# A change to a kernel

A Trainium2 kernel in raw Bass. Each change is traced through the code before it is run; then its result is given, and at the end why.

## The inputs

The reference program's inputs, by name, type and shape:

~~~text
L0_attn_x: float32 [8, 512, 128]
L0_attn_w_qkv: float32 [384, 128]
L0_attn_w_out: float32 [128, 128]
L0_ffn_ln1_g: float32 [128]
L0_ffn_ln1_b: float32 [128]
L0_ffn_ln2_g: float32 [128]
L0_ffn_ln2_b: float32 [128]
L0_ffn_w_qkv: float32 [128, 384]
L0_ffn_w_o: float32 [128, 128]
L0_ffn_w_gate: float32 [128, 8]
L0_ffn_w1: float32 [8, 128, 512]
L0_ffn_b1: float32 [8, 512]
L0_ffn_w2: float32 [8, 512, 128]
L0_ffn_b2: float32 [8, 128]
~~~

## The kernel

This version passes the check below. Parts that the changes do not touch are left out, as marked.

~~~python
from contextlib import ExitStack
import numpy as np
import concourse.bass as bass
from concourse import mybir
F32 = mybir.dt.float32
BF16 = mybir.dt.bfloat16
U32 = mybir.dt.uint32
ALU = mybir.AluOpType
ACT = mybir.ActivationFunctionType
AX_X = mybir.AxisListType.X
P = 128
B, T, C = 8, 512, 128
NT = T // P
H, HD = 16, 8
# ... lines 15 to 19 left out
NEG = -3e38
LOCAL, CAUSAL = 0, 1
# ... lines 22 to 35 stand in the diff
}
STEPS = {layer: GROUPS * len(CHUNKS[layer]) for layer in CHUNKS}
# ... lines 38 to 57 stand in the diff
class Iteration:
    def __init__(self, pair, rep):
# ... lines 60 to 62 left out
    def exists(self, off):
        return 0 <= self.rep + off < UNITS
    def layer(self, off):
        return LOCAL if self.rep + off < B else CAUSAL
    def unit(self, off):
        return self.pair * 2 + (self.parity + off)
    def batch(self, off):
        return self.unit(off) - (0 if self.layer(off) == LOCAL else B)
    def slot(self, off):
        return (self.parity + off) % 2
    def same_parity_before(self, off):
        return self.pair + (self.parity + off) // 2
# ... lines 75 to 78 left out
    def jobs(self, step):
        return JOBS[self.layer_now].get(step, ())
    def banks_at(self, step):
        if not self.exists(1) or step not in MAX_STEPS[self.layer_now]:
            return range(0)
# ... lines 84 to 89 stand in the diff
        def sb(name, shape, dt=F32):
            return ctx.enter_context(nc.sbuf_tensor(name, shape, dt))
        def sem(name):
            return ctx.enter_context(nc.semaphore(name))
        tokens = sb("tokens", [P, B, NT, C])
        resid = sb("resid", [P, B, NT, C])
# ... lines 96 to 103 left out
        norms = sb("norms", [P, 4])
        ident = sb("ident", [P, P])
# ... lines 106 to 111 stand in the diff
        parts = [sb(f"parts_{s}", [P, PARTS, T], BF16) for s in "qk"]
        rest = [sb(f"rest_{s}", [P, T]) for s in "qk"]
        q_st = [sb(f"q_st{i}", [P, H, T], BF16) for i in range(2)]
        k_st = [sb(f"k_st{i}", [P, H, T], BF16) for i in range(2)]
        v_aug = [sb(f"v_aug{i}", [P, NT, H, VW]) for i in range(2)]
        row_max = [sb(f"row_max{i}", [P, NT, H]) for i in range(2)]
# ... lines 118 to 124 stand in the diff
        y = sb("y", [P, NT, C])
        moe_in = sb("moe_in", [P, NT, C])
        moe_in_t = sb("moe_in_t", [P, T])
        norm_sb = {kind: (sb(f"stats_{kind}", [P, NT, 6]), sb(f"mean_var_{kind}", [P, NT, 2]), sb(f"var_eps_{kind}", [P, NT]),
                          sb(f"rstd_{kind}", [P, NT])) for kind in ("x1", "h", "moe", "final")}
# ... lines 130 to 134 left out
        gap = sb("gap", [P, NT])
        gap_exp = sb("gap_exp", [P, NT])
# ... lines 137 to 149 left out
        max_ps = [bank(f"max_ps{i}") for i in range(2)]
        o_ps = [bank(f"o_ps{i}") for i in range(2)]
# ... lines 152 to 158 stand in the diff
        consts = sem("consts")
# ... lines 160 to 166 stand in the diff
        h_ready = sem("h_ready")
        xt_ps, xt_sb = sem("xt_ps"), sem("xt_sb")
        q_ps, k_ps = sem("q_ps"), sem("k_ps")
        part0 = [sem(f"part0_{s}") for s in "qk"]
        rest_ready = [sem(f"rest_{s}_ready") for s in "qk"]
# ... lines 172 to 178 stand in the diff
        hi_ready, lo_ready = sem("hi_ready"), sem("lo_ready")
        shift_in = [sem(f"shift_in{i}") for i in range(2)]
        scores_ready = sem("scores_ready")
        exp_done = sem("exp_done")
        masked = sem("masked")
        pv_done = sem("pv_done")
        o_copied = sem("o_copied")
        ot_ps, inv_ready, on_ready = sem("ot_ps"), sem("inv_ready"), sem("on_ready")
        ont_ps, ont_sb = sem("ont_ps"), sem("ont_sb")
        proj_ps, y_ready = sem("proj_ps"), sem("y_ready")
        LN = {}
        for kind in ("x1", "h", "moe", "final"):
            LN[kind] = [sem(f"ln_{kind}_{what}") for what in ("stats", "mean", "var", "rstd")]
        x1_ready = sem("x1_ready")
        sum_ready = sem("sum_ready")
        moe_in_ready = sem("moe_in_ready")
        xf_ps, xf_sb, xf_kept = sem("xf_ps"), sem("xf_sb"), sem("xf_kept")
        logits_ps, logits_sb = sem("logits_ps"), sem("logits_sb")
        routed = sem("routed")
        gap_exped = sem("gap_exped")
# ... lines 199 to 203 left out
        ROUTE = ("vals", "idx", "idf", "sum", "w0", "w1", "eq0", "eq1", "p0", "p1", "gates")
# ... lines 205 to 209 left out
        def chunks_before(it, off):
            return it.before(off, GROUP * STEPS[LOCAL], GROUP * STEPS[CAUSAL])
        def steps_before(it, off):
            return it.before(off, STEPS[LOCAL], STEPS[CAUSAL])
        def banks_before(it, off):
            return it.before(off, len(BANKS[LOCAL]), len(BANKS[CAUSAL]))
        dve_stands, pool_stands, sp_stands = sem("dve_stands"), sem("pool_stands"), sem("sp_stands")
# ... lines 217 to 230 left out
        def _(sp):
            def load_tokens(it, off):
# ... lines 233 to 271 stand in the diff
                sp.dma_start(out[b].rearrange("(t p) c -> p t c", p=P), result[:, :, :]).then_inc(result_out, 16)
            run_experts(sp, batch_row)
            sp.wait_ge(result_out, 16 * B)
# ... lines 275 to 280 stand in the diff
            nc.gpsimd.memset(mask_b[:, :, :], 0.0).then_inc(consts, 1)
            pool.wait_ge(consts, 2)
            for one in (ident, ident_b):
# ... lines 284 to 291 left out
            for stack in k_st:
                nc.gpsimd.memset(stack[:, :, :].rearrange("p h t -> p (h t)").bitcast(F32), 0.0).then_inc(pool_zeroed, 1)
            def root(kind, n):
                pool.wait_ge(LN[kind][2], n + 1)
                _, _, var_eps, rstd = norm_sb[kind]
                nc.gpsimd.tensor_tensor(rstd[:, :], var_eps[:, :], neg_half[:, :], ALU.pow).then_inc(LN[kind][3], 1)
# ... lines 298 to 303 stand in the diff
                        ahead = [col + P for _, _, n, col in chunk if it.layer_now == LOCAL and n > P]
                        for c in range(GROUP):
                            n = k * GROUP + c
                            pool.wait_ge(exp_done, chunks_before(it, 0) + n + 1)
                            pool.sem_inc(pool_stands, 1)
                            for columns, sign in ((own, 1), (ahead, -1)):
                                if not columns:
                                    continue
                                step = columns[-1] - columns[0] or P
# ... lines 313 to 317 left out
                                else:
                                    pattern = [[sign, P]]
# ... lines 320 to 336 stand in the diff
            def batch_row(b):
                root("final", b)
            run_experts(pool, batch_row)
        @block.scalar
        def _(act):
# ... lines 342 to 347 left out
            for i, v in enumerate((g1, b1, g2, b2)):
                act.dma_start(norms[:, i:i + 1], v.unsqueeze(1)).then_inc(attn_w, 16)
# ... lines 350 to 354 left out
            nc.scalar.activation(bias1_t[:, :], misc[1][:, C:C + E * FT], ACT.Copy).then_inc(setup_sb, 1)
            act.dma_start(w1_sb[:, :, :], w1.rearrange("e d f -> d e f")).then_inc(moe_w, 16)
            act.dma_start(w2_sb[:, :, :, :].rearrange("p e f c -> p (e f) c"),
                          w2.rearrange("e (f p) c -> p (e f) c", p=P)).then_inc(moe_w, 16)
            act.dma_start(bias2_sb[:, :], bias2).then_inc(moe_w, 16)
# ... lines 360 to 370 stand in the diff
                            n = k * GROUP + c
                            act.wait_ge(scores_ready, chunks_before(it, 0) + n + 1)
# ... lines 373 to 412 stand in the diff
                act.wait_ge(gate_t_ps, b + 1)
                act.wait_ge(bias2_ps, b)
                nc.scalar.activation(gate_t, misc[0][0:E, :], ACT.Copy).then_inc(gate_t_sb, 1)
                for e in range(E):
                    for f in range(FT):
# ... lines 418 to 423 left out
                        nc.scalar.activation(hidden[:, n % RING, :], hidden_ps[f][:, :], ACT.Gelu_apprx_tanh,
                                             bias=bias1_t[:, n:n + 1]).then_inc(hidden_ready, 1)
            run_experts(act, batch_row)
        @block.vector
        def _(dve):
# ... lines 429 to 435 left out
            def norm_stats(kind, n, source, ready):
                stats_done, mean_done, var_done, _ = LN[kind]
                stats, mean_var, var_eps, _ = norm_sb[kind]
                dve.wait_ge(ready, n)
                for t in range(NT):
                    last = nc.vector.bn_stats(stats[:, t, :], source[:, t, :])
                last.then_inc(stats_done, 1)
                dve.wait_ge(stats_done, n + 1)
                dve.sem_inc(dve_stands, 1)
                for t in range(NT):
                    last = nc.vector.bn_aggr(mean_var[:, t, :], stats[:, t, :])
                last.then_inc(mean_done, 1)
                dve.wait_ge(mean_done, n + 1)
                nc.vector.tensor_scalar(var_eps[:, :], mean_var[:, :, 1], EPS, None, ALU.add).then_inc(var_done, 1)
            def norm_apply(kind, n, source, target, ready):
                _, mean_var, _, rstd = norm_sb[kind]
                dve.wait_ge(LN[kind][3], n + 1)
                for t in range(NT):
                    last = nc.vector.tensor_scalar(target[:, t, :], source[:, t, :], mean_var[:, t, 0:1], rstd[:, t:t + 1],
                                                   ALU.subtract, ALU.mult)
# ... lines 456 to 462 stand in the diff
                dve.wait_ge(inv_ready, n + 1)
                dve.wait_ge(ont_ps, floor0(it.unit(-1)))
                nc.vector.tensor_tensor(o_norm[:, t, :].rearrange("p (h d) -> p h d", d=HD), o_view[:, :, 0:HD],
                                        inv_sum[:, :].unsqueeze(2).to_broadcast([P, H, HD]), ALU.mult).then_inc(on_ready, 1)
            def finish(it):
                dve.wait_ge(proj_ps, it.unit(0))
                b = it.batch(-1)
                proj = misc[1][:, :].rearrange("p (t c) -> p t c", c=C)
                if it.layer(-1) == LOCAL:
                    dve.wait_ge(tokens_in, 16)
                    dve.wait_ge(x1_ready, b)
                    nc.vector.tensor_tensor(y[:, :, :], proj, tokens[:, b, :, :], ALU.add).then_inc(y_ready, 1)
                    dve.wait_ge(y_ready, it.unit(0))
                    norm_stats("x1", b, y, x1_ready)
                else:
                    dve.wait_ge(x1_ready, B)
                    dve.wait_ge(moe_in_ready, b)
                    dve.wait_ge(sum_ready, b)
                    nc.vector.tensor_tensor(y[:, :, :], proj, resid[:, b, :, :], ALU.add).then_inc(y_ready, 1)
                    dve.wait_ge(y_ready, it.unit(0))
                    dve.wait_ge(h_ready, b + 1)
                    nc.vector.tensor_tensor(resid[:, b, :, :], y[:, :, :], resid[:, b, :, :], ALU.add).then_inc(sum_ready, 1)
                    norm_stats("moe", b, y, moe_in_ready)
# ... lines 486 to 492 left out
            def route(it):
                b = it.batch(-1)
                done = {name: b * len(ROUTE) + (i + 1) for i, name in enumerate(ROUTE)}
                dve.wait_ge(routed, b * len(ROUTE))
                dve.wait_ge(logits_ps, b + 1)
                nc.vector.tensor_copy(logits[:, :, :].rearrange("p t e -> p (t e)"), misc[1][:, 0:NT * E]).then_inc(logits_sb, 1)
                dve.wait_ge(logits_sb, b + 1)
                dve.sem_inc(dve_stands, 1)
                for t in range(NT):
                    last = nc.vector.max(top_val[:, t, :], logits[:, t, :])
                last.then_inc(routed, 1)
                dve.wait_ge(routed, done["vals"])
                dve.sem_inc(dve_stands, 1)
                for t in range(NT):
                    nc.vector.max_index(top_idx[:, t, :], top_val[:, t, :], logits[:, t, :])
# ... lines 508 to 513 stand in the diff
                nc.vector.reciprocal(top_w[:, 0, :], gap_sum[:, :]).then_inc(routed, 1)
                dve.wait_ge(routed, done["w0"])
                nc.vector.tensor_tensor(top_w[:, 1, :], gap_exp[:, :], top_w[:, 0, :], ALU.mult).then_inc(routed, 1)
                dve.wait_ge(routed, done["w1"])
                for r in range(TOP):
                    nc.vector.tensor_tensor(pick[:, r, :, :], expert_ids[:, :, :],
                                            top_idf[:, :, r:r + 1].to_broadcast([P, NT, E]), ALU.is_equal).then_inc(routed, 1)
                dve.wait_ge(routed, done["eq1"])
                for r in range(TOP):
                    nc.vector.tensor_tensor(pick[:, r, :, :], pick[:, r, :, :],
                                            top_w[:, r, :].unsqueeze(2).to_broadcast([P, NT, E]), ALU.mult).then_inc(routed, 1)
                dve.wait_ge(routed, done["p1"])
# ... lines 526 to 531 stand in the diff
                        dve.wait_ge(max_filled, banks_before(it, 1) + (n + 1))
                        dve.wait_ge(maxt_ps, floor0(it.unit(0)))
# ... lines 534 to 578 stand in the diff
                dve.wait_ge(gate_t_ps, b)
                nc.vector.tensor_copy(gate_now[:, :, :], gates[:, b, :, :]).then_inc(gate_now_ready, 1)
# ... lines 581 to 602 left out
        def _(pe):
            pe.wait_ge(consts, 3)
            pe.wait_ge(attn_w, ATTN_LOADS)
            for s in range(3):
                last = nc.tensor.transpose(misc[0][:, s * C:(s + 1) * C], y[:, s, :], ident[:, :])
# ... lines 608 to 613 stand in the diff
                types = len(CHUNKS[it.layer_now])
                h = (k // types) * GROUP + c
                p = it.slot(0)
                if n == 0:
                    pe.wait_ge(shift_in[p], (it.same_parity_before(0) + 1) * 32)
                pe.wait_ge(exp_done, floor0(chunks_before(it, 0) + (n - 1)))
# ... lines 620 to 622 left out
                last.then_inc(scores_ready, 1)
            def times_v(it, off, k):
                layer = it.layer(off)
                types = len(CHUNKS[layer])
                g, p = k // types, it.slot(off)
                pe.wait_ge(masked, chunks_before(it, off) + (k + 1) * GROUP)
                if k == 0:
                    pe.wait_ge(v_ready, it.unit(off + 1))
                if k % types == 0:
                    pe.wait_ge(o_copied, floor0(it.unit(off) * GROUPS + (g - 1)))
# ... lines 633 to 639 stand in the diff
            def max_bank(it, n):
# ... lines 641 to 649 stand in the diff
                                     k_st[p][:, h0 + m, first:first + keys], start=True, stop=False)
                    tiles = 2 if layer == LOCAL and i > 0 else 1
                    last = nc.tensor.matmul(max_ps[n % 2][:, (m + 1) * keys - tiles * P:(m + 1) * keys], ident_b[:, :],
                                            mask_b[:, 2 - tiles:2, :].rearrange("p n k -> p (n k)"), start=False, stop=True)
                last.then_inc(max_filled, 1)
            def side_jobs(it, k):
# ... lines 656 to 663 stand in the diff
                                                wq_sb[it.layer(1)][:, 2 * C:3 * C], start=True, stop=True)
                    last.then_inc(v_ps, 1)
                if it.exists(-1):
                    for t in range(NT):
# ... lines 668 to 683 stand in the diff
                    for t in range(NT):
                        last = nc.tensor.transpose(misc[0][:, t * P:(t + 1) * P], o_norm[:, t, :], ident[:, :])
                    last.then_inc(ont_ps, 1)
                if "out" in jobs and it.exists(-1):
                    pe.wait_ge(ont_sb, it.unit(0))
# ... lines 689 to 691 left out
                    last.then_inc(proj_ps, 1)
                if "xt" in jobs and it.exists(2):
                    p = it.slot(2)
                    if it.layer(2) == LOCAL:
# ... lines 696 to 713 stand in the diff
                    nc.tensor.matmul(misc[0][:, :], w[:, C:2 * C], x_t[:, :], start=True, stop=True).then_inc(k_ps, 1)
# ... lines 715 to 722 stand in the diff
                    if "route" in jobs:
                        pe.wait_ge(xf_sb, it.batch(0))
                        for t in range(NT):
                            last = nc.tensor.matmul(misc[1][:, t * E:(t + 1) * E], moe_in_t[:, t * P:(t + 1) * P], wg_sb[:, :],
                                                    start=True, stop=True)
# ... lines 728 to 737 stand in the diff
            def iteration(it):
# ... lines 739 to 820 left out
~~~

## The check

Each version is built for the chip and then run in the instruction-level simulator with its race detector on. The run must end, and the outputs must be finite and agree with the reference within bounds. A version can fail by a data race, a semaphore race, a deadlock, NaN or inf, wrong values, a read of memory that it has not written, or a refusal by the build. The simulator fills memory that was never written with NaN and refuses most reads of bytes that still belong to an earlier tile. The race detector takes semaphore waits and drains, with what follows from them, as order. Queue order serves between TensorE's matmuls and transposes, except in the row-tile case below; on another engine it does not order a compute instruction's write after an earlier compute instruction's read, whatever the distance. It also counts as data races, when nothing orders them, two engines on one PSUM bank and 32-partition quadrant, reads included; two matmuls from different row tiles of one tiling mode into one bank and quadrant; and two Pool instructions in which different Q7 cores both read or both write the same 16 partitions, the cores being counted from each operand's start partition. A wait on an engine's compute instruction covers its earlier compute instructions. Most reads of SBUF or PSUM bytes last written under another tensor's name are refused, padding included.

## Change 1, to the kernel above

~~~diff
--- before.py
+++ after.py
@@ -22,14 +22,15 @@
 UNITS = 2 * B
 GROUP = 4
 GROUPS = H // GROUP
-VW = 32
+VW = 16
+QUAD = 32
 Q_PARTS = (0, 0, 0, 1, 1, 2)
 K_PARTS = (0, 1, 2, 0, 1, 0)
 SLOTS = len(Q_PARTS)
 SHIFT_ROW = SLOTS * HD
 SHIFT_ROWS = 2
 PARTS = 3
-QK_DMAS = 2 * SLOTS + 1
+STACK_ROWS = SHIFT_ROW + SHIFT_ROWS
 CHUNKS = {
     LOCAL: (((0, 0, 256, 0), (1, 128, 256, 256)), ((2, 256, 256, 0), (3, 384, 128, 256))),
     CAUSAL: (((0, 0, 512, 0),), ((1, 128, 384, 0), (3, 384, 128, 384)), ((2, 256, 256, 0),)),
@@ -38,20 +39,20 @@
 RING = 2 * GROUP
 def max_banks(layer):
     out = []
-    for i in range(NT):
-        first = max(0, i - 1) * P if layer == LOCAL else 0
-        keys = (i + 1) * P - first
-        heads = T // keys
-        out += [(i, h, heads, first, keys) for h in range(0, H, heads)]
+    for g in range(GROUPS):
+        for i in range(NT):
+            first = max(0, i - 1) * P if layer == LOCAL else 0
+            keys = (i + 1) * P - first
+            heads = T // keys
+            out += [(i, h, heads, first, keys) for h in range(g * GROUP, (g + 1) * GROUP, heads)]
     return out
 BANKS = {layer: max_banks(layer) for layer in (LOCAL, CAUSAL)}
 JOBS = {
-    LOCAL: {1: ("v", "t0"), 2: ("t1", "t2", "t3", "h_stats"), 3: ("on", "h"), 4: ("out", "xt"), 5: ("qk", "norm"), 6: ("xf",),
-            7: ("shift", "route")},
-    CAUSAL: {1: ("v", "t0"), 2: ("t1", "t2", "t3", "h_stats"), 3: ("on", "h"), 4: ("out", "xt"), 5: ("qk", "norm"), 7: ("xf",),
-             8: ("route",), 10: ("shift",)},
+    LOCAL: {0: ("v",), 1: ("xt",), 2: ("qk",), 3: ("t0", "t1"), 4: ("t2", "t3"), 5: ("on",), 6: ("out", "shift")},
+    CAUSAL: {0: ("v",), 1: ("xt",), 2: ("qk",), 3: ("t0", "t1"), 4: ("t2", "t3"), 5: ("on",), 6: ("out",), 8: ("xf",),
+             9: ("route", "shift")},
 }
-MAX_STEPS = {LOCAL: range(2, 7), CAUSAL: range(2, 10)}
+MAX_STEPS = {LOCAL: range(0, 6), CAUSAL: range(0, 9)}
 SEGMENTS = [(-2, 0), (-1, 0), (0, 0), (1, 0), (2, 2), (6, 0), (7, 0), (8, 0), (9, 0), (10, 2), (14, 0), (15, 0), (16, 0)]
 def floor0(n):
     return max(0, n) if isinstance(n, int) else n
@@ -84,6 +85,8 @@
         n, steps = len(BANKS[self.layer(1)]), MAX_STEPS[self.layer_now]
         k = step - steps[0]
         return range(n * k // len(steps), n * (k + 1) // len(steps))
+    def after(self, step):
+        return self.jobs(step - 1)
 def build(nc, x, w_qkv1, w_out1, g1, b1, g2, b2, w_qkv2, w_o2, w_gate, w1, bias1, w2, bias2, out):
     ctx = ExitStack()
     with ctx:
@@ -106,6 +109,7 @@
         ident_b = sb("ident_b", [P, P], BF16)
         mask_b = sb("mask_b", [P, 2, P], BF16)
         ones_b = sb("ones_b", [SHIFT_ROWS, T], BF16)
+        zeros_b = sb("zeros_b", [SHIFT_ROWS, T], BF16)
         expert_ids = sb("expert_ids", [P, NT, E])
         h_in = [sb(f"h_in{i}", [P, NT, C]) for i in range(2)]
         x_t = sb("x_t", [P, T])
@@ -118,7 +122,7 @@
         shift_hi = sb("shift_hi", [H, T], BF16)
         shift_lo = sb("shift_lo", [H, T], BF16)
         probs = sb("probs", [P, RING, T])
-        o_t = sb("o_t", [P, GROUPS, T])
+        o_t = [sb(f"o_t{i}", [P, GROUPS, T]) for i in range(2)]
         inv_sum = sb("inv_sum", [P, H])
         o_norm = sb("o_norm", [P, NT, C])
         o_norm_t = sb("o_norm_t", [P, T])
@@ -152,7 +156,7 @@
         misc = [bank(f"misc{i}") for i in range(2)]
         hidden_ps = score_ps + max_ps
         y_ps = o_ps
-        scratch = nc.dram_tensor("parts_dram", (2, 2, PARTS, P, T), BF16, kind="Internal").ap()
+        scratch = nc.dram_tensor("parts_dram", (2, 2, STACK_ROWS, H, T), BF16, kind="Internal").ap()
         attn_w = sem("attn_w")
         moe_w = sem("moe_w")
         tokens_in = sem("tokens_in")
@@ -160,7 +164,8 @@
         zeroed = sem("zeroed")
         va_cleared = sem("va_cleared")
         pool_zeroed = sem("pool_zeroed")
-        ones_in = sem("ones_in")
+        shift_rows = sem("shift_rows")
+        o_cleared = sem("o_cleared")
         setup_ps = sem("setup_ps")
         setup_sb = sem("setup_sb")
         h_loaded = [sem(f"h_loaded{i}") for i in range(2)]
@@ -172,7 +177,7 @@
         part1 = [sem(f"part1_{s}") for s in "qk"]
         part2 = [sem(f"part2_{s}") for s in "qk"]
         stored = [sem(f"stored_{s}") for s in "qk"]
-        qk_loaded = [sem(f"qk_loaded{i}") for i in range(2)]
+        qk_loaded = [[sem(f"qk_loaded{i}_{g}") for g in range(GROUPS)] for i in range(2)]
         v_ps, v_ready = sem("v_ps"), sem("v_ready")
         max_filled, max_taken = sem("max_filled"), sem("max_taken")
         maxt_ps = sem("maxt_ps")
@@ -233,39 +238,54 @@
                 p = it.slot(off)
                 sp.wait_ge(xt_ps, floor0(it.unit(off - 1)))
                 sp.dma_start(h_in[p][:, :, :], x[it.batch(off)].rearrange("(t p) c -> p t c", p=P)).then_inc(h_loaded[p], 16)
+            def store_parts(it, off):
+                p = it.slot(off)
+                for side, which in ((0, Q_PARTS), (1, K_PARTS)):
+                    sp.wait_ge(part2[side], it.unit(off + 1))
+                    for g in range(GROUPS):
+                        sp.wait_ge(qk_loaded[p][g], floor0(it.same_parity_before(off) * 32))
+                    sp.sem_inc(sp_stands, 1)
+                    for s, part in enumerate(which):
+                        sp.dma_start(scratch[p, side, s * HD:(s + 1) * HD].rearrange("d h t -> h d t"),
+                                     parts[side][:, part, :]).then_inc(stored[side], 16)
+            def load_group(it, off, g):
+                p = it.slot(off)
+                for side in range(2):
+                    sp.wait_ge(stored[side], it.unit(off + 1) * (16 * SLOTS))
+                sp.sem_inc(sp_stands, 1)
+                if it.exists(off - 2):
+                    types = len(CHUNKS[it.layer(off - 2)])
+                    sp.wait_ge(scores_ready, chunks_before(it, off - 2) + (g + 1) * types * GROUP)
+                    sp.sem_inc(sp_stands, 1)
+                heads = slice(g * GROUP, (g + 1) * GROUP)
+                for side, stack in ((0, q_st[p]), (1, k_st[p])):
+                    sp.dma_start(stack[0:STACK_ROWS, heads, :], scratch[p, side, :, heads, :]).then_inc(qk_loaded[p][g], 16)
+            def write_shift(it, off):
+                p = it.slot(off)
+                sp.wait_ge(lo_ready, it.unit(off + 1))
+                for g in range(GROUPS):
+                    sp.wait_ge(qk_loaded[p][g], (it.same_parity_before(off) + 1) * 32)
+                sp.dma_start(q_st[p][SHIFT_ROW:SHIFT_ROW + 1, :, :], shift_hi[:, :]).then_inc(shift_in[p], 16)
+                sp.dma_start(q_st[p][SHIFT_ROW + 1:SHIFT_ROW + 2, :, :], shift_lo[:, :]).then_inc(shift_in[p], 16)
             def iteration(it):
                 if it.exists(2) and it.layer(2) == LOCAL:
                     load_tokens(it, 2)
+                if it.exists(2):
+                    store_parts(it, 2)
+                    for g in range(GROUPS - 1):
+                        load_group(it, 2, g)
                 if it.exists(1):
-                    p = it.slot(1)
-                    sp.wait_ge(stored[0], it.unit(2) * 16)
-                    sp.wait_ge(stored[1], it.unit(2) * 16)
-                    sp.sem_inc(sp_stands, 1)
-                    sp.wait_ge(scores_ready, floor0(chunks_before(it, 0)))
-                    for side, stack, which in ((0, q_st[p], Q_PARTS), (1, k_st[p], K_PARTS)):
-                        for s, part in enumerate(which):
-                            sp.dma_start(stack[s * HD:(s + 1) * HD, :, :],
-                                         scratch[p, side, part].rearrange("(h d) t -> d h t", d=HD)).then_inc(qk_loaded[p], 16)
-                    sp.dma_start(q_st[p][SHIFT_ROW:SHIFT_ROW + SHIFT_ROWS, :, :],
-                                 q_st[p][SHIFT_ROW + SHIFT_ROWS:SHIFT_ROW + 2 * SHIFT_ROWS, :, :]).then_inc(qk_loaded[p], 16)
+                    write_shift(it, 1)
                 if it.exists(2):
-                    p = it.slot(2)
-                    for side in range(2):
-                        sp.wait_ge(part2[side], it.unit(3))
-                        sp.wait_ge(qk_loaded[p], floor0(it.same_parity_before(2) * (16 * QK_DMAS)))
-                        sp.dma_start(scratch[p, side].rearrange("c r t -> r c t"), parts[side][:, :, :]).then_inc(stored[side], 16)
-                if it.exists(1):
-                    p = it.slot(1)
-                    sp.wait_ge(lo_ready, it.unit(2))
-                    sp.wait_ge(qk_loaded[p], (it.same_parity_before(1) + 1) * (16 * QK_DMAS))
-                    sp.dma_start(q_st[p][SHIFT_ROW:SHIFT_ROW + 1, :, :], shift_hi[:, :]).then_inc(shift_in[p], 16)
-                    sp.dma_start(q_st[p][SHIFT_ROW + 1:SHIFT_ROW + 2, :, :], shift_lo[:, :]).then_inc(shift_in[p], 16)
+                    load_group(it, 2, GROUPS - 1)
             sp.wait_ge(consts, 1)
+            for p in range(2):
+                for side, rows in ((0, zeros_b), (1, ones_b)):
+                    sp.dma_start(scratch[p, side, SHIFT_ROW:STACK_ROWS],
+                                 rows[:, :].unsqueeze(1).to_broadcast([SHIFT_ROWS, H, T])).then_inc(shift_rows, 16)
+            sp.wait_ge(shift_rows, 64)
             sp.wait_ge(zeroed, 2)
             sp.wait_ge(pool_zeroed, 2)
-            for p in range(2):
-                sp.dma_start(k_st[p][SHIFT_ROW:SHIFT_ROW + SHIFT_ROWS, :, :],
-                             ones_b[:, :].unsqueeze(1).to_broadcast([SHIFT_ROWS, H, T])).then_inc(ones_in, 16)
             run(sp, iteration)
             def batch_row(b):
                 sp.wait_ge(result_ready, b + 1)
@@ -275,6 +295,7 @@
         @block.gpsimd
         def _(pool):
             nc.gpsimd.memset(neg_half[:, :], -0.5)
+            nc.gpsimd.memset(zeros_b[:, :], 0.0)
             nc.gpsimd.memset(ones_b[:, :], 1.0).then_inc(consts, 1)
             nc.gpsimd.memset(ident[:, :], 0.0)
             nc.gpsimd.memset(ident_b[:, :], 0.0)
@@ -298,6 +319,11 @@
             def iteration(it):
                 types = len(CHUNKS[it.layer_now])
                 for k in range(it.steps):
+                    taken = it.after(k)
+                    if k == 0 and it.exists(2) and it.layer(2) == CAUSAL:
+                        root("h", it.batch(2))
+                    if "out" in taken and it.exists(-1):
+                        root("x1" if it.layer(-1) == LOCAL else "moe", it.batch(-1))
                     if it.exists(0):
                         chunk = CHUNKS[it.layer_now][k % types]
                         own = [col for _, _, _, col in chunk]
@@ -320,17 +346,12 @@
                                 last = nc.gpsimd.affine_select(out=view, in_=view, compare_op=ALU.is_ge, fill=0.0, base=0,
                                                                pattern=pattern, channel_multiplier=-sign)
                             last.then_inc(masked, 1)
-                    jobs = it.jobs(k)
-                    if "qk" in jobs and it.exists(2):
+                    if "qk" in it.after(k - 1) and it.exists(2):
                         for side in range(2):
                             pool.wait_ge(part1[side], it.unit(3))
                             nc.gpsimd.tensor_tensor(parts[side][:, 2, :], rest[side][:, :], parts[side][:, 1, :],
                                                     ALU.subtract).then_inc(part2[side], 1)
-                    if "h_stats" in jobs and it.exists(2) and it.layer(2) == CAUSAL:
-                        root("h", it.batch(2))
-                    if "out" in jobs and it.exists(-1):
-                        root("x1" if it.layer(-1) == LOCAL else "moe", it.batch(-1))
-                    if "xf" in jobs and it.exists(-1) and it.layer(-1) == CAUSAL:
+                    if "xf" in taken and it.exists(-1) and it.layer(-1) == CAUSAL:
                         pool.wait_ge(xf_sb, it.batch(0))
                         nc.gpsimd.tensor_copy(tokens_t[:, it.batch(-1), :], moe_in_t[:, :]).then_inc(xf_kept, 1)
             run(pool, iteration)
@@ -360,11 +381,46 @@
             def copy_o(it, off, g):
                 types = len(CHUNKS[it.layer(off)])
                 act.wait_ge(pv_done, steps_before(it, off) + (g + 1) * types)
-                act.wait_ge(ot_ps, floor0(it.unit(off) * NT))
-                nc.scalar.activation(o_t[:, g, :], o_ps[g % 2][:, :], ACT.Copy).then_inc(o_copied, 1)
+                act.wait_ge(ot_ps, floor0(it.unit(off - 1) * NT))
+                nc.scalar.activation(o_t[it.slot(off)][:, g, :], o_ps[g % 2][:, :], ACT.Copy).then_inc(o_copied, 1)
             def iteration(it):
                 types = len(CHUNKS[it.layer_now])
                 for k in range(it.steps):
+                    taken = it.after(k)
+                    if k == 1 and it.exists(-1):
+                        copy_o(it, -1, GROUPS - 1)
+                    if k > types and k % types == 1 and it.exists(0):
+                        copy_o(it, 0, k // types - 1)
+                    if "on" in taken and it.exists(-1):
+                        act.wait_ge(ont_ps, it.unit(0))
+                        act.wait_ge(proj_ps, floor0(it.unit(-1)))
+                        nc.scalar.activation(o_norm_t[:, :], misc[0][:, :], ACT.Copy).then_inc(ont_sb, 1)
+                    if "xt" in taken and it.exists(2):
+                        act.wait_ge(xt_ps, it.unit(3))
+                        act.wait_ge(v_ps, floor0(it.unit(2)))
+                        if it.layer(2) == LOCAL:
+                            nc.scalar.activation(x_t[:, :], misc[0][:, :], ACT.Copy).then_inc(xt_sb, 1)
+                        else:
+                            nc.scalar.activation(x_t[:, :], misc[0][:, :], ACT.Identity, scale=norms[:, 0:1],
+                                                 bias=norms[:, 1:2]).then_inc(xt_sb, 1)
+                    if "qk" in taken and it.exists(2):
+                        for side, filled, ps in ((0, q_ps, misc[1]), (1, k_ps, misc[0])):
+                            act.wait_ge(filled, it.unit(3))
+                            act.wait_ge(stored[side], floor0(it.unit(2) * (16 * SLOTS)))
+                            nc.scalar.activation(parts[side][:, 0, :], ps[:, :], ACT.Copy).then_inc(part0[side], 1)
+                    if "qk" in it.after(k - 1) and it.exists(2):
+                        for side in range(2):
+                            act.wait_ge(rest_ready[side], it.unit(3))
+                            nc.scalar.activation(parts[side][:, 1, :], rest[side][:, :], ACT.Copy).then_inc(part1[side], 1)
+                    if it.exists(-1) and it.layer(-1) == CAUSAL:
+                        if "xf" in taken:
+                            act.wait_ge(xf_ps, it.batch(0))
+                            act.wait_ge(xf_kept, floor0(it.batch(-1)))
+                            nc.scalar.activation(moe_in_t[:, :], misc[1][:, :], ACT.Identity, scale=norms[:, 2:3],
+                                                 bias=norms[:, 3:4]).then_inc(xf_sb, 1)
+                        if "route" in it.after(k - 1):
+                            act.wait_ge(routed, it.batch(-1) * len(ROUTE) + 2)
+                            nc.scalar.activation(gap_exp[:, :], gap[:, :], ACT.Exp).then_inc(gap_exped, 1)
                     if it.exists(0):
                         width = sum(n for _, _, n, _ in CHUNKS[it.layer_now][k % types])
                         for c in range(GROUP):
@@ -373,40 +429,6 @@
                             act.wait_ge(pv_done, floor0(steps_before(it, 0) + (k - 1)))
                             nc.scalar.activation(probs[:, n % RING, 0:width], score_ps[n % 2][:, 0:width], ACT.Exp,
                                                  scale=SCALE).then_inc(exp_done, 1)
-                    if k == 0 and it.exists(-1):
-                        copy_o(it, -1, GROUPS - 1)
-                    if k > 0 and k % types == 0 and it.exists(0):
-                        copy_o(it, 0, k // types - 1)
-                    jobs = it.jobs(k)
-                    if "on" in jobs and it.exists(-1):
-                        act.wait_ge(ont_ps, it.unit(0))
-                        act.wait_ge(proj_ps, floor0(it.unit(-1)))
-                        nc.scalar.activation(o_norm_t[:, :], misc[0][:, :], ACT.Copy).then_inc(ont_sb, 1)
-                    if "xt" in jobs and it.exists(2):
-                        act.wait_ge(xt_ps, it.unit(3))
-                        act.wait_ge(v_ps, floor0(it.unit(2)))
-                        if it.layer(2) == LOCAL:
-                            nc.scalar.activation(x_t[:, :], misc[0][:, :], ACT.Copy).then_inc(xt_sb, 1)
-                        else:
-                            nc.scalar.activation(x_t[:, :], misc[0][:, :], ACT.Identity, scale=norms[:, 0:1],
-                                                 bias=norms[:, 1:2]).then_inc(xt_sb, 1)
-                    if "qk" in jobs and it.exists(2):
-                        for side, filled, ps in ((0, q_ps, misc[1]), (1, k_ps, misc[0])):
-                            act.wait_ge(filled, it.unit(3))
-                            act.wait_ge(stored[side], floor0(it.unit(2) * 16))
-                            nc.scalar.activation(parts[side][:, 0, :], ps[:, :], ACT.Copy).then_inc(part0[side], 1)
-                        for side in range(2):
-                            act.wait_ge(rest_ready[side], it.unit(3))
-                            nc.scalar.activation(parts[side][:, 1, :], rest[side][:, :], ACT.Copy).then_inc(part1[side], 1)
-                    if it.exists(-1) and it.layer(-1) == CAUSAL:
-                        if "xf" in jobs:
-                            act.wait_ge(xf_ps, it.batch(0))
-                            act.wait_ge(xf_kept, floor0(it.batch(-1)))
-                            nc.scalar.activation(moe_in_t[:, :], misc[1][:, :], ACT.Identity, scale=norms[:, 2:3],
-                                                 bias=norms[:, 3:4]).then_inc(xf_sb, 1)
-                        if "route" in jobs:
-                            act.wait_ge(routed, it.batch(-1) * len(ROUTE) + 2)
-                            nc.scalar.activation(gap_exp[:, :], gap[:, :], ACT.Exp).then_inc(gap_exped, 1)
             run(act, iteration)
             act.wait_ge(pv_done, STEPS_ALL)
             def batch_row(b):
@@ -456,7 +478,7 @@
                 last.then_inc(ready, 1)
             def divide(it, t):
                 n = it.unit(-1) * NT + t
-                o_view = misc[t % 2][:, :].rearrange("p (h w) -> p h w", w=VW)
+                o_view = misc[t % 2][:, :].rearrange("p (h w) -> p h w", w=QUAD)
                 dve.wait_ge(on_ready, n)
                 dve.wait_ge(ot_ps, n + 1)
                 nc.vector.reciprocal(inv_sum[:, :].unsqueeze(2), o_view[:, :, HD:HD + 1]).then_inc(inv_ready, 1)
@@ -508,6 +530,9 @@
                 nc.vector.tensor_tensor(gap[:, :], top_val[:, :, 1], top_val[:, :, 0], ALU.subtract).then_inc(routed, 1)
                 dve.wait_ge(routed, done["idx"])
                 nc.vector.tensor_copy(top_idf[:, :, :], top_idx[:, :, 0:TOP]).then_inc(routed, 1)
+            def weigh(it):
+                b = it.batch(-1)
+                done = {name: b * len(ROUTE) + (i + 1) for i, name in enumerate(ROUTE)}
                 dve.wait_ge(gap_exped, b + 1)
                 nc.vector.tensor_scalar(gap_sum[:, :], gap_exp[:, :], 1.0, None, ALU.add).then_inc(routed, 1)
                 dve.wait_ge(routed, done["sum"])
@@ -526,6 +551,47 @@
                 nc.vector.tensor_tensor(gates[:, b, :, :], pick[:, 0, :, :], pick[:, 1, :, :], ALU.add).then_inc(routed, 1)
             def iteration(it):
                 for k in range(it.steps):
+                    taken = it.after(k)
+                    if it.exists(2) and it.layer(2) == CAUSAL:
+                        b = it.batch(2)
+                        if k == 0:
+                            dve.wait_ge(x1_ready, b + 1)
+                            norm_stats("h", b, resid[:, b, :, :], h_ready)
+                        if k == 1:
+                            dve.wait_ge(xt_ps, it.unit(1))
+                            norm_apply("h", b, resid[:, b, :, :], h_in[it.slot(2)], h_ready)
+                    if "v" in taken and it.exists(1):
+                        dve.wait_ge(v_ps, it.unit(2))
+                        dve.wait_ge(zeroed, 4)
+                        dve.wait_ge(pv_done, floor0(steps_before(it, 0)))
+                        nc.vector.tensor_copy(v_aug[it.slot(1)][:, :, :, 0:HD].rearrange("p t h d -> p (t h) d"),
+                                              misc[1][:, :].rearrange("p (n d) -> p n d", d=HD)).then_inc(v_ready, 1)
+                    if "qk" in taken and it.exists(2):
+                        for side, ps in ((0, misc[1]), (1, misc[0])):
+                            dve.wait_ge(part0[side], it.unit(3))
+                            dve.wait_ge(part2[side], floor0(it.unit(2)))
+                            nc.vector.tensor_tensor(rest[side][:, :], ps[:, :], parts[side][:, 0, :],
+                                                    ALU.subtract).then_inc(rest_ready[side], 1)
+                    if it.exists(-1):
+                        for t in range(NT):
+                            if f"t{t}" in taken:
+                                divide(it, t)
+                        if "out" in taken:
+                            finish(it)
+                    if "shift" in taken and it.exists(1):
+                        p = it.slot(0)
+                        dve.wait_ge(maxt_ps, it.unit(2))
+                        if it.exists(0):
+                            dve.wait_ge(shift_in[p], (it.same_parity_before(0) + 1) * 32)
+                        nc.vector.tensor_scalar(shift_hi[:, :], misc[0][0:H, :], -1.0, None, ALU.mult).then_inc(hi_ready, 1)
+                        dve.wait_ge(hi_ready, it.unit(2))
+                        nc.vector.scalar_tensor_tensor(out=shift_lo[:, :], in0=misc[0][0:H, :], scalar=-1.0, in1=shift_hi[:, :],
+                                                       op0=ALU.mult, op1=ALU.subtract).then_inc(lo_ready, 1)
+                    if it.exists(-1) and it.layer(-1) == CAUSAL:
+                        if "route" in taken:
+                            route(it)
+                        if "route" in it.after(k - 1):
+                            weigh(it)
                     for n in it.banks_at(k):
                         i, h, heads, _, keys = BANKS[it.layer(1)][n]
                         p = it.slot(1)
@@ -534,45 +600,8 @@
                         nc.vector.tensor_reduce(row_max[p][:, i, h:h + heads],
                                                 max_ps[n % 2][:, :][:, 0:heads * keys].rearrange("p (h k) -> p h k", k=keys),
                                                 AX_X, ALU.max).then_inc(max_taken, 1)
-                    jobs = it.jobs(k)
-                    if "v" in jobs and it.exists(1):
-                        dve.wait_ge(v_ps, it.unit(2))
-                        dve.wait_ge(zeroed, 4)
-                        dve.wait_ge(pv_done, floor0(steps_before(it, 0)))
-                        nc.vector.tensor_copy(v_aug[it.slot(1)][:, :, :, 0:HD].rearrange("p t h d -> p (t h) d"),
-                                              misc[1][:, :].rearrange("p (n d) -> p n d", d=HD)).then_inc(v_ready, 1)
-                    if it.exists(-1):
-                        for t in range(NT):
-                            if f"t{t}" in jobs:
-                                divide(it, t)
-                    if it.exists(2) and it.layer(2) == CAUSAL:
-                        b = it.batch(2)
-                        if "h_stats" in jobs:
-                            dve.wait_ge(x1_ready, b + 1)
-                            norm_stats("h", b, resid[:, b, :, :], h_ready)
-                        if "h" in jobs:
-                            dve.wait_ge(xt_ps, it.unit(1))
-                            norm_apply("h", b, resid[:, b, :, :], h_in[it.slot(2)], h_ready)
-                    if "norm" in jobs and it.exists(-1):
+                    if "out" in taken and it.exists(-1):
                         finish_norm(it)
-                    if "out" in jobs and it.exists(-1):
-                        finish(it)
-                    if "qk" in jobs and it.exists(2):
-                        for side, ps in ((0, misc[1]), (1, misc[0])):
-                            dve.wait_ge(part0[side], it.unit(3))
-                            dve.wait_ge(part2[side], floor0(it.unit(2)))
-                            nc.vector.tensor_tensor(rest[side][:, :], ps[:, :], parts[side][:, 0, :],
-                                                    ALU.subtract).then_inc(rest_ready[side], 1)
-                    if "route" in jobs and it.exists(-1) and it.layer(-1) == CAUSAL:
-                        route(it)
-                    if "shift" in jobs and it.exists(1):
-                        p = it.slot(0)
-                        dve.wait_ge(maxt_ps, it.unit(2))
-                        dve.wait_ge(shift_in[p], floor0((it.same_parity_before(0) + 1) * 32) if it.exists(0) else 0)
-                        nc.vector.tensor_scalar(shift_hi[:, :], misc[0][0:H, :], -1.0, None, ALU.mult).then_inc(hi_ready, 1)
-                        dve.wait_ge(hi_ready, it.unit(2))
-                        nc.vector.scalar_tensor_tensor(out=shift_lo[:, :], in0=misc[0][0:H, :], scalar=-1.0, in1=shift_hi[:, :],
-                                                       op0=ALU.mult, op1=ALU.subtract).then_inc(lo_ready, 1)
             run(dve, iteration)
             def batch_row(b):
                 dve.wait_ge(routed, (b + 1) * len(ROUTE))
@@ -608,6 +637,10 @@
             last.then_inc(setup_ps, 1)
             nc.tensor.transpose(misc[1][:, 0:C], wo1_raw, ident[:, :])
             nc.tensor.transpose(misc[1][:, C:C + E * FT], bias1_raw, ident[0:E * FT, 0:E * FT]).then_inc(setup_ps, 1)
+            pe.wait_ge(zeroed, 2)
+            for o in o_ps:
+                last = nc.tensor.matmul(o[:, :], q_st[0][:, 0, 0:P], q_st[0][:, 0, :], start=True, stop=True)
+            last.then_inc(o_cleared, 1)
             pe.wait_ge(setup_sb, 1)
             def score_chunk(it, k, c):
                 n = k * GROUP + c
@@ -633,7 +666,7 @@
                 for j, q0, width, col in CHUNKS[layer][k % types]:
                     for c in range(GROUP):
                         slot = (k * GROUP + c) % RING
-                        last = nc.tensor.matmul(o_ps[g % 2][c * VW:(c + 1) * VW, q0:q0 + width], v_aug[p][:, j, g * GROUP + c, :],
+                        last = nc.tensor.matmul(o_ps[g % 2][c * QUAD:c * QUAD + VW, q0:q0 + width], v_aug[p][:, j, g * GROUP + c, :],
                                                 probs[:, slot, col:col + width], start=(j == 0), stop=(j == NT - 1),
                                                 skip_group_check=True)
                 last.then_inc(pv_done, 1)
@@ -641,9 +674,8 @@
                 layer = it.layer(1)
                 i, h0, heads, first, keys = BANKS[layer][n]
                 p = it.slot(1)
-                if n == 0:
-                    pe.wait_ge(qk_loaded[p], (it.same_parity_before(1) + 1) * (16 * QK_DMAS))
-                    pe.wait_ge(ones_in, 32)
+                if i == 0 and first == 0 and h0 % GROUP == 0:
+                    pe.wait_ge(qk_loaded[p][h0 // GROUP], (it.same_parity_before(1) + 1) * 32)
                 pe.wait_ge(max_taken, floor0(banks_before(it, 1) + (n - 1)))
                 for m in range(heads):
                     nc.tensor.matmul(max_ps[n % 2][:, m * keys:(m + 1) * keys], q_st[p][:, h0 + m, i * P:(i + 1) * P],
@@ -656,8 +688,10 @@
                 jobs = it.jobs(k)
                 if "v" in jobs and it.exists(1):
                     pe.wait_ge(rest_ready[0], it.unit(2))
-                    if it.exists(-2) and it.layer(-2) == CAUSAL:
-                        pe.wait_ge(logits_sb, it.batch(-1))
+                    if it.exists(-2):
+                        pe.wait_ge(y_ready, it.unit(-1))
+                        if it.layer(-2) == CAUSAL:
+                            pe.wait_ge(logits_sb, it.batch(-1))
                     pe.wait_ge(xt_sb, it.unit(2))
                     for t in range(NT):
                         last = nc.tensor.matmul(misc[1][:, t * C:(t + 1) * C], x_t[:, t * P:(t + 1) * P],
@@ -668,16 +702,19 @@
                         if f"t{t}" not in jobs:
                             continue
                         if t == 0:
-                            pe.wait_ge(lo_ready, floor0(it.unit(1)) if it.exists(0) else UNITS)
                             pe.wait_ge(o_copied, it.unit(0) * GROUPS)
-                        elif t == 1 and it.exists(1):
+                        if t >= 2:
+                            pe.wait_ge(on_ready, it.unit(-1) * NT + (t - 1))
+                        elif it.exists(2):
+                            pe.wait_ge(rest_ready[1 - t], it.unit(3))
+                        elif t == 0:
+                            pe.wait_ge(lo_ready, UNITS)
+                        elif it.exists(1):
                             pe.wait_ge(v_ready, it.unit(2))
-                        elif t == 1 and it.exists(-2):
+                        else:
                             pe.wait_ge(logits_sb, it.batch(-1))
-                        else:
-                            pe.wait_ge(on_ready, it.unit(-1) * NT + (t - 1))
                         for g in range(GROUPS):
-                            last = nc.tensor.transpose(misc[t % 2][:, g * P:(g + 1) * P], o_t[:, g, t * P:(t + 1) * P], ident[:, :])
+                            last = nc.tensor.transpose(misc[t % 2][:, g * P:(g + 1) * P], o_t[it.slot(-1)][:, g, t * P:(t + 1) * P], ident[:, :])
                         last.then_inc(ot_ps, 1)
                 if "on" in jobs and it.exists(-1):
                     pe.wait_ge(on_ready, it.unit(0) * NT)
@@ -696,18 +733,16 @@
                         pe.wait_ge(h_loaded[p], (it.same_parity_before(2) + 1) * 16)
                     else:
                         pe.wait_ge(h_ready, it.batch(3))
-                    if it.exists(-1):
-                        pe.wait_ge(ont_sb, it.unit(0))
-                    elif it.exists(0):
+                    if it.exists(0):
                         pe.wait_ge(lo_ready, it.unit(1))
+                    elif it.exists(1):
+                        pe.wait_ge(rest_ready[1], it.unit(2))
                     for t in range(NT):
                         last = nc.tensor.transpose(misc[0][:, t * P:(t + 1) * P], h_in[p][:, t, :], ident[:, :])
                     last.then_inc(xt_ps, 1)
                 if "qk" in jobs and it.exists(2):
                     pe.wait_ge(xt_sb, it.unit(3))
-                    if it.exists(-1):
-                        pe.wait_ge(y_ready, it.unit(0))
-                    elif it.exists(1):
+                    if it.exists(1):
                         pe.wait_ge(v_ready, it.unit(2))
                     w = wq_sb[it.layer(2)]
                     nc.tensor.matmul(misc[1][:, :], w[:, 0:C], x_t[:, :], start=True, stop=True).then_inc(q_ps, 1)
@@ -715,8 +750,6 @@
                 if it.exists(-1) and it.layer(-1) == CAUSAL:
                     if "xf" in jobs:
                         pe.wait_ge(moe_in_ready, it.batch(0))
-                        if it.exists(2):
-                            pe.wait_ge(rest_ready[0], it.unit(3))
                         for t in range(NT):
                             last = nc.tensor.transpose(misc[1][:, t * P:(t + 1) * P], moe_in[:, t, :], ident[:, :])
                         last.then_inc(xf_ps, 1)
@@ -728,10 +761,10 @@
                         last.then_inc(logits_ps, 1)
                 if "shift" in jobs and it.exists(1):
                     pe.wait_ge(max_taken, banks_before(it, 2))
-                    if it.exists(2):
+                    if it.exists(-1):
+                        pe.wait_ge(ont_sb, it.unit(0))
+                    elif it.exists(2):
                         pe.wait_ge(rest_ready[1], it.unit(3))
-                    elif it.exists(-1):
-                        pe.wait_ge(ont_sb, it.unit(0))
                     for i in range(NT):
                         last = nc.tensor.transpose(misc[0][0:H, i * P:(i + 1) * P], row_max[it.slot(1)][:, i, :], ident[:, :])
                     last.then_inc(maxt_ps, 1)
~~~

### Trace

1. Hunks in order.
 - Constants: `VW` 16, new `QUAD` 32, `STACK_ROWS` 50; `QK_DMAS` removed.
 - `max_banks` becomes group-major. `JOBS` and `MAX_STEPS` are rescheduled, and `after(step)` returns the jobs of the step before.
 - Buffers: new `zeros_b`; `o_t` doubled; `scratch` becomes (2, 2, 50, 16, 512).
 - Semaphores: `ones_in` becomes `shift_rows`; new `o_cleared`; `qk_loaded` is split per slot and group.
 - SP: `store_parts`, `load_group`, `write_shift`, and constant rows written to DRAM.
 - Pool: a memset of `zeros_b`; roots moved ahead of the masks.
 - ACT: evacuations moved to the start of the next step; `copy_o` later and into two buffers.
 - DVE: `divide` uses `QUAD`; `weigh` is split from `route`; jobs moved one step on.
 - PE: clearing matmuls into `o_ps`; `times_v` writes 16 rows per quadrant; waits changed in `max_bank`, "v", "t0" and "t1", "xt", "qk", "xf" and "shift".

2. Bank list. LOCAL, per group: i=0 has 128 keys and 4 heads, one bank; i=1, 2, 3 have 256 keys and 2 heads, two banks each. That is 7 per group, 28 in all. CAUSAL: 1+2+4+4 = 11 per group, 44 in all. `i == 0 and first == 0 and h0 % GROUP == 0` is true once per group and precedes that group's other banks. `banks_at` ends at step 5 (LOCAL) or 8 (CAUSAL), before "shift" at 6 or 9. The order is consistent.

3. Stack path. `scratch[p, side, s*8:(s+1)*8]` viewed as "h d t" has 16*8*512 elements, as does `parts[side][:, part, :]` with 128*512, and partition h*8+d meets (h, d). Differing shapes of equal count also appear in the passing `shift_hi` DMA. Rows 48 and 49 receive zeros (q) and ones (k). `consts` >= 1 covers both Pool memsets, and `shift_rows` reaches 4*16 = 64 before any load. Each group load adds 32, matching every `qk_loaded` wait. Each unit's store adds 6*16 = 96 per side, matching `16 * SLOTS`.

4. Does a group load overwrite stack rows still in use? For unit u+2, group g, `scores_ready` covers `(g + 1) * types * GROUP` chunks of unit u. The max matmuls of unit u precede those scores in PE program order, and the Trainium skill's tensor engine page states that matmuls complete in order. Closed.

5. `o_ps` with 16 rows per quadrant. `copy_o` reads 128 partitions, so rows 16 to 31 of each quadrant need a writer. The new loop `for o in o_ps:` writes [128, 512] with `start=True` from zeroed `q_st[0]`. ACT waits on `pv_done`, a later PE matmul. A later `start=(j == 0)` clears bits and keeps data, as the Trainium skill's PSUM page says. The four heads use distinct quadrants. Closed. The `v_aug` memsets are left out, so their shape handling cannot be checked.

6. `o_t` reuse. `copy_o` for unit u waits for `ot_ps` >= (u-1)*4, which is every transpose of unit u-2, the last user of that slot. The last group is copied at k=1 of the next iteration; the others at k=3, 5, 7 (LOCAL) or 4, 7, 10 (CAUSAL). "t0" at step 3 waits for `o_copied` >= `it.unit(0) * GROUPS`, satisfied from k=1. Closed.

7. Bank reuse in steady state, for example rep 4.
 - `misc[1]`: "v" waits for `y_ready` >= 3 (unit 2 finished); q waits for `v_ready` >= 6; t1 waits for `rest_ready[0]` >= 7; t3 waits for `on_ready`; "out" follows the "on" wait for all divides; "xf" follows `moe_in_ready`.
 - `misc[0]`: "xt" waits for `lo_ready` >= 5; k waits for `xt_sb`; t0 waits for `rest_ready[1]` >= 7; "shift" waits for `ont_sb`.
 Each earlier reader is covered. At rep -1, "xt" waits for `rest_ready[1]` >= 1, produced at rep -2.

8. Early and middle scheduling. For layer(2) CAUSAL (rep 6), DVE computes stats at k=0, Pool does `root("h")` at k=0, and DVE applies at k=1 before its bank work. PE "xt" at step 1 waits for `h_ready`. There is no circle. "out" at LOCAL step 6 is taken at step 7, the last step. "route" at 9 is taken at 10, and `weigh` runs at 11, also within the 12 steps.

9. Tail iterations, where `exists(2)` is false. `UNITS` is 16, so this starts at rep 14, a separate entry `(14, 0)` in `SEGMENTS`. The new chain is `if t >= 2` / `elif it.exists(2)` / `elif t == 0: pe.wait_ge(lo_ready, UNITS)`. At rep 14, `exists(-1)` is true (unit 13), so "t0" runs and waits for `lo_ready` >= 16. The removed line asked for `floor0(it.unit(1))` when `exists(0)` held, which is 15 here.

10. How far can `lo_ready` be at that point? DVE increments it once per "shift", and the neighbouring `dve.wait_ge(hi_ready, it.unit(2))` confirms the counting: rep -1 gives 1, rep 0 gives 2, rep 13 gives 15. The increment to 16 belongs to rep 14, for unit 15.

11. Can rep 14's increment arrive before PE passes "t0"? Its layer is CAUSAL: "t0" is at step 3 and "shift" at step 9. DVE's shift is in step 10 and first waits for `maxt_ps` >= `it.unit(2)` = 16. That sixteenth `maxt_ps` increment comes from PE's "shift" transposes at step 9, behind the blocked "t0" wait in the same PE stream. No other printed line increments `lo_ready`. `side_jobs(it, k)` selects by `JOBS[...].get(step)`, so "shift" cannot come earlier unless the left-out body of PE's `iteration` calls steps out of order; nothing printed suggests that.

12. Consequence: PE waits for `lo_ready` 16, DVE needs PE's `maxt_ps` 16, and PE would issue it six steps later. SP's `write_shift` for unit 15 also waits for `lo_ready` 16. At reps 15 and 16 the same wait would already be met, so only rep 14 closes the circle, and it does so on every schedule.

13. Remaining places. `write_shift` waits for `lo_ready` and all four group loads, so the max matmuls of that unit have read the zero rows. `shift_hi` is rewritten only after `shift_in` of the previous unit. `parts` are rewritten by ACT only after `stored`, and `rest` by DVE only after `part2`. No race is found before rep 14.

14. Forecast: the data paths and bank handovers traced are ordered, while the "t0" wait at rep 14 needs an increment that the same PE queue enables only later. This circular wait is certain and outranks any doubt about left-out lines. The run should stop in a deadlock.

Verdict before the run: it deadlocks (chance of passing: 4 in 100).

### Result

The version deadlocked.

~~~text
DeadlockException: Deadlock detected!
simulate(): machine quiescent with 41 timeline(s) still parked — deadlock:
  core 0 I-13930: parked on SemWait { wait: SyncWait { sync_type: semaphore, id: 142, ant_name: Some("lo_ready"), wait_mode: sem_ge_imm, wait_value: Some(16), wait_reg: None }, receive_overhead_ns: 29 }
  core 0 I-1395
~~~

## Trying a fix

Steps 9 to 12 found this fault: the message's `lo_ready` wait of 16 matches rep 14, where only 15 precedes "shift". The cut message names no engine. Restoring `it.unit(1)` while `exists(0)` holds covers `misc[0]`'s last reader; `UNITS` stays right at rep 16.

~~~diff
--- before.py
+++ after.py
@@ -709,5 +709,5 @@
                             pe.wait_ge(rest_ready[1 - t], it.unit(3))
                         elif t == 0:
-                            pe.wait_ge(lo_ready, UNITS)
+                            pe.wait_ge(lo_ready, it.unit(1) if it.exists(0) else UNITS)
                         elif it.exists(1):
                             pe.wait_ge(v_ready, it.unit(2))
~~~

At rep 14 the wait becomes 15, given by rep 13, whose shift is the last read of `misc[0]` before "t0". Reps 15 and 16 still ask for 16, which rep 14 can now supply. The t1 waits there, `v_ready` 16 and then `logits_sb` 6 and 7, are reachable. The remaining risk is a fault in the tail or the expert part, never reached before; the printed waits there look sound, so a pass is likely. Chance of passing: 82 in 100.

The patched version passed the check.

The run confirms that the `lo_ready` wait of 16 at rep 14 was the blockage and that the waits behind it, with the expert part, pass the check; it was not run on a chip. The patch cures the fault: it restores the earlier condition at t0 where `it.exists(2)` is false, and gives up neither a part of the change nor an overlap that the kernel could have had. The printed code shows no other place to mend.

## Why change 1 failed

The deciding rule is code arithmetic: a wait must not need an increment that is enabled only later on its own queue. Before change 1, `floor0(it.unit(1)) if it.exists(0) else UNITS` kept the two tail cases apart. A chip would hang too, since the Trainium skill's page on debugging hangs lists unsatisfiable semaphore waits as a cause (not run).

The trace in hindsight. The forecast was right. Steps 9 to 11 hold and decided it. Step 11 leaned on the left-out body of PE's `iteration` for the order of steps; the parked wait for 16 agrees with that reading. Step 5 left the `v_aug` memsets open; the patched version passed, which settles them for the simulator only. The same pass supports the closures of steps 2 to 8 and 13 within the check. No second fault showed.

To carry over. When a change reorders the branches that choose a semaphore wait, evaluate each branch at the iterations that take it, and compare the count it asks for with the increments, on any engine, that can arrive without anything later on the waiting queue.
